# A change to a kernel

A Trainium2 kernel in Tile for eight cores. Each change is traced through the code before it is run; then its result is given, and at the end why.

## The inputs

From the reference program:

~~~python
kernel_name = 'mk_adj_resnorm_d4_adj_r2_e7fe7d'
~~~

The reference program's inputs, by name, type and shape, before any split over the cores:

~~~text
x: bfloat16 [2048, 256]
adj: bfloat16 [2048, 2048]
L0_gnn_W_sa: bfloat16 [256, 256]
L0_gnn_a_sa: bfloat16 [1, 512]
L0_gnn_W_gcnb: bfloat16 [256, 256]
L0_gnn_b_gcnb: bfloat16 [256]
L0_gnn_Wa: bfloat16 [1, 512]
L0_gnn_ba: bfloat16 [1]
L0_gnn_Wb: bfloat16 [1, 512]
L0_gnn_bb: bfloat16 [1]
L1_gnn_W: bfloat16 [8, 256, 32]
L1_gnn_b: bfloat16 [8, 32]
L2_gnn_W: bfloat16 [256, 256]
L2_gnn_b: bfloat16 [256]
L3_gnn_W: bfloat16 [256, 256]
L3_gnn_b: bfloat16 [256]
~~~

## The kernel

This version passes the check below.

~~~python
from concourse import bass, mybir
from concourse.masks import make_identity
BF = mybir.dt.bfloat16
F32 = mybir.dt.float32
ALU = mybir.AluOpType
ACT = mybir.ActivationFunctionType
C8 = ("core_a", "core_b", "hbm")
EPS = 1e-5
CC = 0.01 / 0.99
def input_shard_spec():
    return {"x": (C8, None), "adj": (C8, None)}
def kernel(tc, ins, outs):
    nc = tc.nc
    out = outs[0]
    groups = [list(range(8))]
    with tc.sbuf_pool(name="sb", bufs=1) as sb, tc.psum_pool(name="ps", bufs=1) as ps:
        xg0 = sb.tile([128, 8, 2, 256], BF, name="xg0")
        srg = sb.tile([128, 8, 2], F32, name="srg")
        xg = [[sb.tile([128, 8, 256], BF, name=f"xg_{l}_{t}") for t in range(2)] for l in range(4)]
        shared = [xg0[:], srg[:]] + [a[:] for p in xg for a in p]
        x_own = sb.tile([128, 2, 256], BF, name="x_own")
        nc.scalar.dma_start(out=x_own[:], in_=ins["x"][:].rearrange("(t p) d -> p t d", p=128))
        wsa = sb.tile([128, 2, 256], BF, name="wsa")
        nc.scalar.dma_start(out=wsa[:], in_=ins["L0_gnn_W_sa"][:].rearrange("(h p) e -> p h e", p=128))
        a_b = sb.tile([128, 512], BF, name="a_b")
        nc.scalar.dma_start(out=a_b[:], in_=ins["L0_gnn_a_sa"][:][0, :].partition_broadcast(128))
        adjn = [sb.tile([128, 2, 512], BF, name=f"adjn{g}") for g in range(4)]
        adj_v =ins["adj"][:].rearrange("(t p) m -> p t m", p=128)
        for g in range(4):
            nc.sync.dma_start(out=adjn[g][:], in_=adj_v[:, :, g * 512 : (g + 1) * 512])
        wrow = sb.tile([8, 128], BF, name="wrow")
        nc.scalar.dma_start(out=wrow[0:4, :], in_=ins["L0_gnn_Wa"][:].rearrange("o (k p) -> (o k) p", p=128))
        nc.scalar.dma_start(out=wrow[4:8, :], in_=ins["L0_gnn_Wb"][:].rearrange("o (k p) -> (o k) p", p=128))
        bab = sb.tile([128, 2], BF, name="bab")
        nc.scalar.dma_start(out=bab[:, 0:1], in_=ins["L0_gnn_ba"][:].partition_broadcast(128))
        nc.scalar.dma_start(out=bab[:, 1:2], in_=ins["L0_gnn_bb"][:].partition_broadcast(128))
        wg = sb.tile([128, 2, 258], BF, name="wg")
        nc.scalar.dma_start(out=wg[:, :, 0:256], in_=ins["L0_gnn_W_gcnb"][:].rearrange("(h p) e -> p h e", p=128))
        bg = sb.tile([1, 256], BF, name="bg")
        nc.scalar.dma_start(out=bg[:], in_=ins["L0_gnn_b_gcnb"][:].unsqueeze(0))
        w1 = sb.tile([128, 2, 8, 32], BF, name="w1")
        for h in range(2):
            nc.sync.dma_start(out=w1[:, h], in_=ins["L1_gnn_W"][:].rearrange("h (k p) e -> k p h e", p=128)[h])
        w2n = sb.tile([128, 2, 256], BF, name="w2n")
        nc.sync.dma_start(out=w2n[:], in_=ins["L2_gnn_W"][:].rearrange("(h p) e -> p h e", p=128))
        w3n = sb.tile([128, 2, 256], BF, name="w3n")
        nc.sync.dma_start(out=w3n[:], in_=ins["L3_gnn_W"][:].rearrange("(h p) e -> p h e", p=128))
        b1 = sb.tile([128, 256], BF, name="b1")
        nc.sync.dma_start(out=b1[:], in_=ins["L1_gnn_b"][:].rearrange("h e -> (h e)").partition_broadcast(128))
        b2 = sb.tile([128, 256], BF, name="b2")
        nc.sync.dma_start(out=b2[:], in_=ins["L2_gnn_b"][:].partition_broadcast(128))
        b3 = sb.tile([128, 256], BF, name="b3")
        nc.sync.dma_start(out=b3[:], in_=ins["L3_gnn_b"][:].partition_broadcast(128))
        ident = sb.tile([128, 128], BF, name="ident")
        make_identity(nc, ident[:])
        ones = sb.tile([128, 128], BF, name="ones")
        nc.vector.memset(ones[:], 1.0)
        mhalf = sb.tile([128, 2], F32, name="mhalf")
        nc.vector.memset(mhalf[:], -0.5)
        with tc.collective(replica_groups=groups, shared_outs=shared, sems=10) as cc:
            sems = list(cc.sems)
            def bcast(i, dst, src, pat):
                return cc.remote_dma_broadcast_einops(dst, src, remote_sem=sems[i], repeat=pat)
            def arrive(i, inc, dst):
                cc.wait_inc(sems[i], inc, acquire=[dst])
            inc = bcast(0, xg0[:], x_own[:], "R p t d -> S p R t d")
            arrive(0, inc, xg0[:])
            xT_ps = ps.tile([128, 2, 256], BF, name="xT_ps", tag="tp", bufs=2)
            for t in range(2):
                for h in range(2):
                    nc.tensor.transpose(xT_ps[:, h, t * 128 : (t + 1) * 128], x_own[:, t, h * 128 : (h + 1) * 128], ident[:])
            xT = sb.tile([128, 2, 256], BF, name="xT")
            nc.scalar.copy(xT[:], xT_ps[:])
            vf = sb.tile([128, 2, 2], F32, name="vf")
            junk = sb.tile([128, 256], F32, name="junk")
            for h in range(2):
                for s in range(2):
                    nc.vector.scalar_tensor_tensor(
                        out=junk[:], in0=wsa[:, h, :], scalar=1.0, in1=a_b[:, (1 - s) * 256 : (2 - s) * 256],
                        op0=ALU.mult, op1=ALU.mult, accum_out=vf[:, h, s : s + 1],
                    )
            wr_ps = ps.tile([128, 8], BF, name="wr_ps", tag="tp", bufs=2)
            nc.tensor.transpose(wr_ps[:], wrow[:], ident[0:8, 0:8])
            vc = sb.tile([128, 2, 4], BF, name="vc")
            nc.vector.tensor_copy(vc[:, :, 0:2], vf[:])
            nc.vector.tensor_copy(vc[:, 0, 2:4], wr_ps[:].rearrange("p (w k) -> p k w", w=2)[:, 2])
            nc.vector.tensor_copy(vc[:, 1, 2:4], wr_ps[:].rearrange("p (w k) -> p k w", w=2)[:, 3])
            nc.vector.tensor_copy(wg[:, 0, 256:258], wr_ps[:].rearrange("p (w k) -> p k w", w=2)[:, 0])
            nc.vector.tensor_copy(wg[:, 1, 256:258], wr_ps[:].rearrange("p (w k) -> p k w", w=2)[:, 1])
            vl = sb.tile([128, 2, 128], BF, name="vl")
            for h in range(2):
                nc.vector.tensor_scalar(vl[:, h, :], ones[:], vf[:, h, 1:2], None, op0=ALU.mult)
            sm_ps = ps.tile([128, 2, 4], F32, name="sm_ps", tag="y", bufs=3)
            k = 0
            for t in range(2):
                for h in range(2):
                    nc.tensor.matmul(sm_ps[:, t, :], lhsT=xT[:, h, t * 128 : (t + 1) * 128], rhs=vc[:, h, :], start=(k == 0), stop=(k == 3), skip_group_check=True)
                    k += 1
            sm = sb.tile([128, 2, 4], F32, name="sm")
            nc.vector.tensor_copy(sm[:], sm_ps[:])
            sr = sb.tile([128, 2], F32, name="sr")
            nc.vector.tensor_copy(sr[:], sm[:, :, 0])
            inc = bcast(1, srg[:], sr[:], "R p t -> S p R t")
            arrive(1, inc, srg[:])
            sl_ps = ps.tile([128, 256], F32, name="sl_ps", tag="y", bufs=3)
            for h in range(2):
                nc.tensor.matmul(sl_ps[:], lhsT=vl[:, h, :], rhs=xT[:, h, :], start=(h == 0), stop=(h == 1))
            sl = sb.tile([128, 256], F32, name="sl")
            nc.vector.tensor_copy(sl[:], sl_ps[:])
            epn = sb.tile([128, 2], F32, name="epn")
            nc.scalar.activation(epn[:], sm[:, :, 1], ACT.Exp, scale=0.01)
            nc.vector.tensor_scalar(epn[:], epn[:], EPS, None, op0=ALU.mult)
            aT = sb.tile([128, 16, 256], BF, name="aT")
            mT = sb.tile([128, 16, 256], BF, name="mT")
            for g in range(4):
                tp = ps.tile([128, 4, 256], BF, name="tp", tag="tp", bufs=2)
                for j in range(4):
                    for t in range(2):
                        nc.tensor.transpose(tp[:, j, t * 128 : (t + 1) * 128], adjn[g][:, t, j * 128 : (j + 1) * 128], ident[:])
                nc.scalar.copy(aT[:, g * 4 : g * 4 + 4, :], tp[:])
                nc.vector.tensor_scalar(mT[:, g * 4 : g * 4 + 4, :], tp[:], 0.0, None, op0=ALU.not_equal)
            sc1 = sb.tile([128, 8, 2], F32, name="sc1")
            sc2 = sb.tile([128, 8, 2], F32, name="sc2")
            nc.vector.tensor_scalar(sc1[:], srg[:], 1.0 + CC, None, op0=ALU.mult)
            nc.vector.tensor_scalar(sc2[:], srg[:], CC, None, op0=ALU.mult)
            eT = sb.tile([128, 16, 256], BF, name="eT")
            for g in range(4):
                w = sb.tile([128, 4, 256], F32, name="w", tag="w", bufs=2)
                for j in range(4):
                    kk = g * 4 + j
                    nc.vector.tensor_scalar(
                        w[:, j, :], sl[:], sc1[:, kk // 2, kk % 2 : kk % 2 + 1], sc2[:, kk // 2, kk % 2 : kk % 2 + 1],
                        op0=ALU.add, op1=ALU.max,
                    )
                ex = sb.tile([128, 4, 256], BF, name="ex", tag="ex", bufs=2)
                nc.scalar.activation(ex[:], w[:], ACT.Exp, scale=-0.99)
                nc.vector.tensor_tensor(eT[:, g * 4 : g * 4 + 4, :], ex[:], mT[:, g * 4 : g * 4 + 4, :], op=ALU.mult)
            def spmm(t, lhs, rhs_t):
                acc = ps.tile([128, 2, 128], F32, name="acc", tag="acc", bufs=3)
                first = True
                for kk in range(16):
                    for h in range(2):
                        nc.tensor.matmul(
                            acc[:, h, :], lhsT=lhs(kk)[:, h * 128 : (h + 1) * 128], rhs=rhs_t[:, kk, t * 128 : (t + 1) * 128],
                            start=first, stop=(kk == 15 and h == 1), skip_group_check=True,
                        )
                        first = False
                s = sb.tile([128, 2, 128], BF, name="accs", tag="accs", bufs=3)
                nc.vector.tensor_copy(s[:, 0], acc[:, 0])
                nc.scalar.copy(s[:, 1], acc[:, 1])
                return s
            def norm(src, eps_ap, dst, post=None):
                st = sb.tile([128, 6], F32, name="st", tag="st", bufs=4)
                nc.vector.bn_stats(st[:], src)
                mv = sb.tile([128, 2], F32, name="mv", tag="mv", bufs=4)
                nc.vector.bn_aggr(mv[:], st[:])
                rs = sb.tile([128, 1], F32, name="rs", tag="rs", bufs=4)
                nc.vector.tensor_scalar(rs[:], mv[:, 1:2], eps_ap, None, op0=ALU.add)
                nc.gpsimd.tensor_tensor(rs[:], rs[:], mhalf[:, 0:1], op=ALU.pow)
                if post is not None:
                    rs2 = sb.tile([128, 1], F32, name="rs2", tag="rs2", bufs=4)
                    nc.vector.tensor_tensor(rs2[:], rs[:], post[0], op=ALU.mult)
                    nc.vector.tensor_scalar(post[1], src, mv[:, 0:1], rs2[:], op0=ALU.subtract, op1=ALU.mult)
                nc.vector.tensor_scalar(dst, src, mv[:, 0:1], rs[:], op0=ALU.subtract, op1=ALU.mult)
            lhs0 = lambda kk: xg0[:, kk // 2, kk % 2, :]
            tb = sb.tile([128, 2, 256], F32, name="tb")
            att = sb.tile([128, 2, 2], F32, name="att")
            cst = sb.tile([128, 2, 2], F32, name="cst")
            tab = sb.tile([128, 2, 2], F32, name="tab")
            babf = sb.tile([128, 2], F32, name="babf")
            nc.vector.tensor_copy(babf[:], bab[:])
            for t in range(2):
                nc.vector.tensor_tensor(tab[:, t, :], sm[:, t, 2:4], babf[:], op=ALU.add)
            for t in range(2):
                s = spmm(t, lhs0, aT)
                yb = ps.tile([128, 258], F32, name="yb", tag="y", bufs=3)
                for h in range(2):
                    nc.tensor.matmul(yb[:], lhsT=s[:, h, :], rhs=wg[:, h, :], start=(h == 0), stop=False, skip_group_check=True)
                nc.tensor.matmul(yb[:, 0:256], lhsT=ones[0:1, :], rhs=bg[:], start=False, stop=True, skip_group_check=True)
                nc.vector.tensor_tensor(cst[:, t, :], yb[:, 256:258], tab[:, t, :], op=ALU.add)
                nc.scalar.activation(att[:, t, :], cst[:, t, :], ACT.Tanh, scale=0.5)
                nc.vector.tensor_scalar(cst[:, t, :], att[:, t, :], 0.5, 0.5, op0=ALU.mult, op1=ALU.add)
                nc.scalar.activation(tb[:, t, :], yb[:, 0:256], ACT.Copy, scale=cst[:, t, 1:2])
            y0 = [sb.tile([128, 256], BF, name=f"y0_{t}") for t in range(2)]
            for t in range(2):
                dn = ps.tile([128, 1], F32, name="dn", tag="y", bufs=3)
                for kk in range(16):
                    nc.tensor.matmul(dn[:], lhsT=eT[:, kk, t * 128 : (t + 1) * 128], rhs=ones[:, 0:1], start=(kk == 0), stop=(kk == 15))
                ca = sb.tile([128, 1], F32, name="ca", tag="ca", bufs=2)
                nc.vector.tensor_tensor(ca[:], dn[:], epn[:, t : t + 1], op=ALU.add)
                nc.vector.reciprocal(ca[:], ca[:])
                nc.vector.tensor_tensor(ca[:], ca[:], cst[:, t, 0:1], op=ALU.mult)
                s = spmm(t, lhs0, eT)
                ya = ps.tile([128, 256], F32, name="ya", tag="y", bufs=3)
                for h in range(2):
                    nc.tensor.matmul(ya[:], lhsT=s[:, h, :], rhs=wsa[:, h, :], start=(h == 0), stop=(h == 1))
                z = sb.tile([128, 256], F32, name="z", tag="z", bufs=2)
                nc.vector.scalar_tensor_tensor(out=z[:], in0=ya[:], scalar=ca[:], in1=tb[:, t, :], op0=ALU.mult, op1=ALU.add)
                th = sb.tile([128, 256], F32, name="th", tag="th", bufs=2)
                nc.scalar.activation(th[:], z[:], ACT.Tanh, scale=0.5)
                u = sb.tile([128, 256], F32, name="u", tag="u", bufs=2)
                nc.vector.scalar_tensor_tensor(out=u[:], in0=th[:], scalar=0.5, in1=x_own[:, t, :], op0=ALU.mult, op1=ALU.add)
                norm(u[:], EPS, y0[t][:])
                inc = bcast(2 + t, xg[0][t][:], y0[t][:], "R p d -> S p R d")
                arrive(2 + t, inc, xg[0][t][:])
            dg_ps = ps.tile([128, 2], F32, name="dg_ps", tag="y", bufs=3)
            for t in range(2):
                for kk in range(16):
                    nc.tensor.matmul(
                        dg_ps[:, t : t + 1], lhsT=aT[:, kk, t * 128 : (t + 1) * 128], rhs=ones[:, 0:1],
                        start=(t == 0 and kk == 0), stop=(t == 1 and kk == 15), skip_group_check=True,
                    )
            deg = sb.tile([128, 2], F32, name="deg")
            nc.vector.tensor_copy(deg[:], dg_ps[:])
            dis = sb.tile([128, 2], F32, name="dis")
            degp = sb.tile([128, 2], F32, name="degp")
            nc.vector.tensor_scalar(degp[:], deg[:], 1e-8, None, op0=ALU.add)
            nc.gpsimd.tensor_tensor(dis[:], degp[:], mhalf[:], op=ALU.pow)
            sqd = sb.tile([128, 2], F32, name="sqd")
            nc.vector.tensor_tensor(sqd[:], degp[:], dis[:], op=ALU.mult)
            epd = sb.tile([128, 2], F32, name="epd")
            nc.vector.tensor_scalar(epd[:], deg[:], 1e-8, EPS, op0=ALU.add, op1=ALU.mult)
            wT = []
            for i, wn in enumerate((w2n, w3n)):
                wp = ps.tile([128, 2, 256], BF, name="wp", tag="tp", bufs=2)
                for oh in range(2):
                    for ih in range(2):
                        nc.tensor.transpose(wp[:, ih, oh * 128 : (oh + 1) * 128], wn[:, oh, ih * 128 : (ih + 1) * 128], ident[:])
                wt = sb.tile([128, 2, 256], BF, name=f"wT{i}")
                nc.vector.tensor_copy(wt[:], wp[:])
                wT.append(wt)
            prev = y0
            for l in range(1, 4):
                cur = xg[l - 1]
                lhs = lambda kk: cur[kk // 8][:, kk % 8, :]
                nxt = [sb.tile([128, 256], BF, name=f"y{l}_{t}") for t in range(2)]
                for t in range(2):
                    r = sb.tile([128, 256], BF, name="r", tag="r", bufs=2)
                    if l == 1:
                        nc.gpsimd.tensor_tensor(r[:], prev[t][:], b1[:], op=ALU.add)
                    elif l == 2:
                        nc.vector.scalar_tensor_tensor(out=r[:], in0=b2[:], scalar=deg[:, t : t + 1], in1=prev[t][:], op0=ALU.mult, op1=ALU.add)
                    else:
                        r3 = sb.tile([128, 256], F32, name="r3", tag="r3", bufs=2)
                        nc.gpsimd.tensor_tensor(r3[:], prev[t][:], b3[:], op=ALU.add)
                        nc.vector.tensor_scalar(r[:], r3[:], sqd[:, t : t + 1], None, op0=ALU.mult)
                    y = ps.tile([128, 256], F32, name="y", tag="y", bufs=3)
                    nc.tensor.matmul(y[:], lhsT=ident[:], rhs=r[:], start=True, stop=False, skip_group_check=True)
                    acc = ps.tile([128, 2, 128], F32, name="acc", tag="acc", bufs=3)
                    for kk in range(16):
                        c = (kk % 8) * 2 + kk // 8
                        for h in range(2):
                            nc.tensor.matmul(
                                acc[:, h, :], lhsT=lhs(kk)[:, h * 128 : (h + 1) * 128], rhs=aT[:, c, t * 128 : (t + 1) * 128],
                                start=(kk == 0 and h == 0), stop=(kk == 15 and h == 1), skip_group_check=True,
                            )
                    s = sb.tile([128, 2, 128], BF, name="accs", tag="accs", bufs=3)
                    nc.vector.tensor_copy(s[:, 0], acc[:, 0])
                    nc.scalar.copy(s[:, 1], acc[:, 1])
                    for h in range(2):
                        rhs = w1[:, h].rearrange("p h e -> p (h e)") if l == 1 else wT[l - 2][:, h, :]
                        nc.tensor.matmul(y[:], lhsT=s[:, h, :], rhs=rhs, start=False, stop=(h == 1), skip_group_check=True)
                    if l == 2:
                        snd = sb.tile([128, 256], BF, name=f"snd{t}")
                        norm(y[:], EPS, nxt[t][:], post=(dis[:, t : t + 1], snd[:]))
                    else:
                        norm(y[:], EPS if l == 1 else epd[:, t : t + 1], nxt[t][:])
                        snd = nxt[t]
                    inc = bcast(2 + 2 * l + t, xg[l][t][:], snd[:], "R p d -> S p R d")
                    arrive(2 + 2 * l + t, inc, xg[l][t][:])
                prev = nxt
        ov = out.rearrange("(r t p) d -> t p r d", t=2, p=128)
        for t in range(2):
            nc.sync.dma_start(out=ov[t], in_=xg[3][t][:])
~~~

## The check

Each version is built for the chip and then run in the instruction-level simulator with its race detector on. The run must end, and the outputs must be finite and agree with the reference within bounds. A version can fail by a data race, a semaphore race, a deadlock, NaN or inf, wrong values, a read of memory that it has not written, or a refusal by the build. The simulator fills memory that was never written with NaN and refuses most reads of bytes that still belong to an earlier tile. Tile gives a tile its slot at its first write; tiles of one tag take their slots in the order in which the code first writes them, while other ready work may be reordered; a deadlock over slots is found when the kernel is built.

## Change 1, to the kernel above

~~~diff
--- before.py
+++ after.py
@@ -4,6 +4,7 @@
 F32 = mybir.dt.float32
 ALU = mybir.AluOpType
 ACT = mybir.ActivationFunctionType
+ENG = mybir.EngineType
 C8 = ("core_a", "core_b", "hbm")
 EPS = 1e-5
 CC = 0.01 / 0.99
@@ -11,263 +12,330 @@
     return {"x": (C8, None), "adj": (C8, None)}
 def kernel(tc, ins, outs):
     nc = tc.nc
+    ins = {k: v[:] for k, v in ins.items()}
     out = outs[0]
     groups = [list(range(8))]
     with tc.sbuf_pool(name="sb", bufs=1) as sb, tc.psum_pool(name="ps", bufs=1) as ps:
-        xg0 = sb.tile([128, 8, 2, 256], BF, name="xg0")
-        srg = sb.tile([128, 8, 2], F32, name="srg")
-        xg = [[sb.tile([128, 8, 256], BF, name=f"xg_{l}_{t}") for t in range(2)] for l in range(4)]
-        shared = [xg0[:], srg[:]] + [a[:] for p in xg for a in p]
-        x_own = sb.tile([128, 2, 256], BF, name="x_own")
-        nc.scalar.dma_start(out=x_own[:], in_=ins["x"][:].rearrange("(t p) d -> p t d", p=128))
-        wsa = sb.tile([128, 2, 256], BF, name="wsa")
-        nc.scalar.dma_start(out=wsa[:], in_=ins["L0_gnn_W_sa"][:].rearrange("(h p) e -> p h e", p=128))
-        a_b = sb.tile([128, 512], BF, name="a_b")
-        nc.scalar.dma_start(out=a_b[:], in_=ins["L0_gnn_a_sa"][:][0, :].partition_broadcast(128))
-        adjn = [sb.tile([128, 2, 512], BF, name=f"adjn{g}") for g in range(4)]
-        adj_v =ins["adj"][:].rearrange("(t p) m -> p t m", p=128)
+        def S(shape, dt, name, **kw):
+            return sb.tile(shape, dt, name=name, **kw)
+        xg0 = [S([128, 8, 256], BF, f"xg0_{t}") for t in range(2)]
+        srg = S([128, 8, 4], F32, "srg")
+        xg = [[S([128, 8, 256], BF, f"xg_{l}_{t}") for t in range(2)] for l in range(4)]
+        shared = [a[:] for a in xg0] + [srg[:]] + [a[:] for p in xg for a in p]
+        ones = S([128, 512], BF, "ones")
+        nc.vector.memset(ones[:], 1.0)
+        epst = S([128, 1], F32, "epst")
+        nc.vector.memset(epst[:], EPS)
+        dge = S([128, 1], F32, "dge")
+        nc.vector.memset(dge[:], 1e-8)
+        mhalf = S([128, 1], F32, "mhalf")
+        nc.vector.memset(mhalf[:], -0.5)
+        x_own = S([128, 2, 256], BF, "x_own")
+        nc.sync.dma_start(out=x_own[:], in_=ins["x"].rearrange("(t p) d -> p t d", p=128))
+        a_row = S([1, 512], BF, "a_row")
+        nc.scalar.dma_start(out=a_row[:], in_=ins["L0_gnn_a_sa"])
+        wsa = S([128, 2, 256], BF, "wsa")
+        nc.sync.dma_start(out=wsa[:], in_=ins["L0_gnn_W_sa"].rearrange("(h p) e -> p h e", p=128))
+        wrow = S([8, 128], BF, "wrow")
+        nc.scalar.dma_start(out=wrow[0:4, :], in_=ins["L0_gnn_Wa"].rearrange("o (k p) -> (o k) p", p=128))
+        nc.scalar.dma_start(out=wrow[4:8, :], in_=ins["L0_gnn_Wb"].rearrange("o (k p) -> (o k) p", p=128))
+        adjn = [S([128, 2, 512], BF, f"adjn{g}") for g in range(4)]
+        adj_v = ins["adj"].rearrange("(t p) m -> p t m", p=128)
         for g in range(4):
             nc.sync.dma_start(out=adjn[g][:], in_=adj_v[:, :, g * 512 : (g + 1) * 512])
-        wrow = sb.tile([8, 128], BF, name="wrow")
-        nc.scalar.dma_start(out=wrow[0:4, :], in_=ins["L0_gnn_Wa"][:].rearrange("o (k p) -> (o k) p", p=128))
-        nc.scalar.dma_start(out=wrow[4:8, :], in_=ins["L0_gnn_Wb"][:].rearrange("o (k p) -> (o k) p", p=128))
-        bab = sb.tile([128, 2], BF, name="bab")
-        nc.scalar.dma_start(out=bab[:, 0:1], in_=ins["L0_gnn_ba"][:].partition_broadcast(128))
-        nc.scalar.dma_start(out=bab[:, 1:2], in_=ins["L0_gnn_bb"][:].partition_broadcast(128))
-        wg = sb.tile([128, 2, 258], BF, name="wg")
-        nc.scalar.dma_start(out=wg[:, :, 0:256], in_=ins["L0_gnn_W_gcnb"][:].rearrange("(h p) e -> p h e", p=128))
-        bg = sb.tile([1, 256], BF, name="bg")
-        nc.scalar.dma_start(out=bg[:], in_=ins["L0_gnn_b_gcnb"][:].unsqueeze(0))
-        w1 = sb.tile([128, 2, 8, 32], BF, name="w1")
-        for h in range(2):
-            nc.sync.dma_start(out=w1[:, h], in_=ins["L1_gnn_W"][:].rearrange("h (k p) e -> k p h e", p=128)[h])
-        w2n = sb.tile([128, 2, 256], BF, name="w2n")
-        nc.sync.dma_start(out=w2n[:], in_=ins["L2_gnn_W"][:].rearrange("(h p) e -> p h e", p=128))
-        w3n = sb.tile([128, 2, 256], BF, name="w3n")
-        nc.sync.dma_start(out=w3n[:], in_=ins["L3_gnn_W"][:].rearrange("(h p) e -> p h e", p=128))
-        b1 = sb.tile([128, 256], BF, name="b1")
-        nc.sync.dma_start(out=b1[:], in_=ins["L1_gnn_b"][:].rearrange("h e -> (h e)").partition_broadcast(128))
-        b2 = sb.tile([128, 256], BF, name="b2")
-        nc.sync.dma_start(out=b2[:], in_=ins["L2_gnn_b"][:].partition_broadcast(128))
-        b3 = sb.tile([128, 256], BF, name="b3")
-        nc.sync.dma_start(out=b3[:], in_=ins["L3_gnn_b"][:].partition_broadcast(128))
-        ident = sb.tile([128, 128], BF, name="ident")
+        bab = S([128, 2], BF, "bab")
+        wg = S([128, 2, 258], BF, "wg")
+        bg = S([1, 256], BF, "bg")
+        nc.sync.dma_start(out=wg[:, :, 0:256], in_=ins["L0_gnn_W_gcnb"].rearrange("(h p) e -> p h e", p=128))
+        nc.sync.dma_start(out=bg[:], in_=ins["L0_gnn_b_gcnb"].unsqueeze(0))
+        nc.sync.dma_start(out=bab[:, 0:1], in_=ins["L0_gnn_ba"].partition_broadcast(128))
+        nc.sync.dma_start(out=bab[:, 1:2], in_=ins["L0_gnn_bb"].partition_broadcast(128))
+        ident = S([128, 128], BF, "ident")
         make_identity(nc, ident[:])
-        ones = sb.tile([128, 128], BF, name="ones")
-        nc.vector.memset(ones[:], 1.0)
-        mhalf = sb.tile([128, 2], F32, name="mhalf")
-        nc.vector.memset(mhalf[:], -0.5)
-        with tc.collective(replica_groups=groups, shared_outs=shared, sems=10) as cc:
+        EN = {ENG.PE, ENG.DVE, ENG.Activation, ENG.Pool}
+        with tc.collective(replica_groups=groups, shared_outs=shared, sems=11) as cc, tc.manual_schedule(engines=EN):
             sems = list(cc.sems)
             def bcast(i, dst, src, pat):
-                return cc.remote_dma_broadcast_einops(dst, src, remote_sem=sems[i], repeat=pat)
-            def arrive(i, inc, dst):
+                inc = cc.remote_dma_broadcast_einops(dst, src, remote_sem=sems[i], repeat=pat)
                 cc.wait_inc(sems[i], inc, acquire=[dst])
-            inc = bcast(0, xg0[:], x_own[:], "R p t d -> S p R t d")
-            arrive(0, inc, xg0[:])
-            xT_ps = ps.tile([128, 2, 256], BF, name="xT_ps", tag="tp", bufs=2)
+            dmy = ps.tile([128, 512], F32, name="dmy", tag="dmy", bufs=1)
+            def warm(n):
+                for _ in range(n):
+                    nc.tensor.matmul(dmy[:], lhsT=ones[:, 0:128], rhs=ones[:], start=True, stop=True, skip_group_check=True)
+            def PT(shape, dt, name, tag, bufs):
+                return ps.tile(shape, dt, name=name, tag=tag, bufs=bufs)
+            warm(6)
+            a_ps = PT([128, 512], F32, "a_ps", "y", 2)
+            nc.tensor.matmul(a_ps[:], lhsT=ones[0:1, 0:128], rhs=a_row[:], start=True, stop=True)
+            xT_ps = PT([128, 2, 256], BF, "xT_ps", "tp", 2)
             for t in range(2):
                 for h in range(2):
                     nc.tensor.transpose(xT_ps[:, h, t * 128 : (t + 1) * 128], x_own[:, t, h * 128 : (h + 1) * 128], ident[:])
-            xT = sb.tile([128, 2, 256], BF, name="xT")
-            nc.scalar.copy(xT[:], xT_ps[:])
-            vf = sb.tile([128, 2, 2], F32, name="vf")
-            junk = sb.tile([128, 256], F32, name="junk")
-            for h in range(2):
-                for s in range(2):
+            xT = S([128, 2, 256], BF, "xT")
+            nc.vector.tensor_copy(xT[:], xT_ps[:])
+            vf = S([128, 2, 2], F32, "vf")
+            junk = S([128, 256], F32, "junk")
+            vc = S([128, 2, 2], BF, "vc")
+            vl = S([128, 2, 128], BF, "vl")
+            def vec(s):
+                for h in range(2):
                     nc.vector.scalar_tensor_tensor(
-                        out=junk[:], in0=wsa[:, h, :], scalar=1.0, in1=a_b[:, (1 - s) * 256 : (2 - s) * 256],
+                        out=junk[:], in0=wsa[:, h, :], scalar=1.0, in1=a_ps[:, (1 - s) * 256 : (2 - s) * 256],
                         op0=ALU.mult, op1=ALU.mult, accum_out=vf[:, h, s : s + 1],
                     )
-            wr_ps = ps.tile([128, 8], BF, name="wr_ps", tag="tp", bufs=2)
-            nc.tensor.transpose(wr_ps[:], wrow[:], ident[0:8, 0:8])
-            vc = sb.tile([128, 2, 4], BF, name="vc")
-            nc.vector.tensor_copy(vc[:, :, 0:2], vf[:])
-            nc.vector.tensor_copy(vc[:, 0, 2:4], wr_ps[:].rearrange("p (w k) -> p k w", w=2)[:, 2])
-            nc.vector.tensor_copy(vc[:, 1, 2:4], wr_ps[:].rearrange("p (w k) -> p k w", w=2)[:, 3])
-            nc.vector.tensor_copy(wg[:, 0, 256:258], wr_ps[:].rearrange("p (w k) -> p k w", w=2)[:, 0])
-            nc.vector.tensor_copy(wg[:, 1, 256:258], wr_ps[:].rearrange("p (w k) -> p k w", w=2)[:, 1])
-            vl = sb.tile([128, 2, 128], BF, name="vl")
+            vec(0)
+            nc.vector.tensor_scalar(vc[:, :, 0:1], vf[:, :, 0:1], 1.0, None, op0=ALU.mult)
+            sr_ps = PT([128, 2], F32, "sr_ps", "y", 2)
+            k = 0
+            for t in range(2):
+                for h in range(2):
+                    nc.tensor.matmul(sr_ps[:, t : t + 1], lhsT=xT[:, h, t * 128 : (t + 1) * 128], rhs=vc[:, h, 0:1], start=(k == 0), stop=(k == 3), skip_group_check=True)
+                    k += 1
+            sr = S([128, 2, 2], F32, "sr")
+            nc.vector.tensor_scalar(sr[:, 0, :], sr_ps[:], 1.0 + CC, None, op0=ALU.mult)
+            nc.vector.tensor_scalar(sr[:, 1, :], sr_ps[:], CC, None, op0=ALU.mult)
+            bcast(0, srg[:], sr[:].rearrange("p a t -> p (a t)"), "R p f -> S p R f")
+            for t in range(2):
+                bcast(1 + t, xg0[t][:], x_own[:, t, :], "R p d -> S p R d")
+            vec(1)
             for h in range(2):
-                nc.vector.tensor_scalar(vl[:, h, :], ones[:], vf[:, h, 1:2], None, op0=ALU.mult)
-            sm_ps = ps.tile([128, 2, 4], F32, name="sm_ps", tag="y", bufs=3)
-            k = 0
-            for t in range(2):
-                for h in range(2):
-                    nc.tensor.matmul(sm_ps[:, t, :], lhsT=xT[:, h, t * 128 : (t + 1) * 128], rhs=vc[:, h, :], start=(k == 0), stop=(k == 3), skip_group_check=True)
-                    k += 1
-            sm = sb.tile([128, 2, 4], F32, name="sm")
-            nc.vector.tensor_copy(sm[:], sm_ps[:])
-            sr = sb.tile([128, 2], F32, name="sr")
-            nc.vector.tensor_copy(sr[:], sm[:, :, 0])
-            inc = bcast(1, srg[:], sr[:], "R p t -> S p R t")
-            arrive(1, inc, srg[:])
-            sl_ps = ps.tile([128, 256], F32, name="sl_ps", tag="y", bufs=3)
+                nc.vector.tensor_scalar(vl[:, h, :], ones[:, 0:128], vf[:, h, 1:2], None, op0=ALU.mult)
+            sl_ps = PT([128, 256], F32, "sl_ps", "y", 2)
             for h in range(2):
                 nc.tensor.matmul(sl_ps[:], lhsT=vl[:, h, :], rhs=xT[:, h, :], start=(h == 0), stop=(h == 1))
-            sl = sb.tile([128, 256], F32, name="sl")
+            sl = S([128, 256], F32, "sl")
             nc.vector.tensor_copy(sl[:], sl_ps[:])
-            epn = sb.tile([128, 2], F32, name="epn")
-            nc.scalar.activation(epn[:], sm[:, :, 1], ACT.Exp, scale=0.01)
-            nc.vector.tensor_scalar(epn[:], epn[:], EPS, None, op0=ALU.mult)
-            aT = sb.tile([128, 16, 256], BF, name="aT")
-            mT = sb.tile([128, 16, 256], BF, name="mT")
+            aT = S([128, 16, 256], BF, "aT")
+            mT = S([128, 16, 256], BF, "mT")
             for g in range(4):
-                tp = ps.tile([128, 4, 256], BF, name="tp", tag="tp", bufs=2)
+                tp = PT([128, 4, 256], BF, "tp", "tp", 2)
                 for j in range(4):
                     for t in range(2):
                         nc.tensor.transpose(tp[:, j, t * 128 : (t + 1) * 128], adjn[g][:, t, j * 128 : (j + 1) * 128], ident[:])
                 nc.scalar.copy(aT[:, g * 4 : g * 4 + 4, :], tp[:])
                 nc.vector.tensor_scalar(mT[:, g * 4 : g * 4 + 4, :], tp[:], 0.0, None, op0=ALU.not_equal)
-            sc1 = sb.tile([128, 8, 2], F32, name="sc1")
-            sc2 = sb.tile([128, 8, 2], F32, name="sc2")
-            nc.vector.tensor_scalar(sc1[:], srg[:], 1.0 + CC, None, op0=ALU.mult)
-            nc.vector.tensor_scalar(sc2[:], srg[:], CC, None, op0=ALU.mult)
-            eT = sb.tile([128, 16, 256], BF, name="eT")
-            for g in range(4):
-                w = sb.tile([128, 4, 256], F32, name="w", tag="w", bufs=2)
+            wr_ps = PT([128, 8], BF, "wr_ps", "tp", 2)
+            nc.tensor.transpose(wr_ps[:], wrow[:], ident[0:8, 0:8])
+            wv = wr_ps[:].rearrange("p (w k) -> p k w", w=2)
+            vx = S([128, 2, 3], BF, "vx")
+            for h in range(2):
+                nc.vector.tensor_copy(vx[:, h, 0:2], wv[:, 2 + h])
+                nc.vector.tensor_copy(wg[:, h, 256:258], wv[:, h])
+                nc.vector.tensor_copy(vx[:, h, 2:3], vf[:, h, 1:2])
+            sm_ps = PT([128, 2, 3], F32, "sm_ps", "y", 2)
+            k = 0
+            for t in range(2):
+                for h in range(2):
+                    nc.tensor.matmul(sm_ps[:, t, :], lhsT=xT[:, h, t * 128 : (t + 1) * 128], rhs=vx[:, h, :], start=(k == 0), stop=(k == 3), skip_group_check=True)
+                    k += 1
+            tab = S([128, 2, 2], F32, "tab")
+            epn = S([128, 2], F32, "epn")
+            eT = S([128, 16, 256], BF, "eT")
+            wt_ = [S([128, 4, 256], F32, f"w{g}") for g in range(2)]
+            ex_ = [S([128, 4, 256], BF, f"ex{g}") for g in range(2)]
+            def e_add(g):
+                w = wt_[g % 2]
                 for j in range(4):
                     kk = g * 4 + j
-                    nc.vector.tensor_scalar(
-                        w[:, j, :], sl[:], sc1[:, kk // 2, kk % 2 : kk % 2 + 1], sc2[:, kk // 2, kk % 2 : kk % 2 + 1],
-                        op0=ALU.add, op1=ALU.max,
-                    )
-                ex = sb.tile([128, 4, 256], BF, name="ex", tag="ex", bufs=2)
-                nc.scalar.activation(ex[:], w[:], ACT.Exp, scale=-0.99)
-                nc.vector.tensor_tensor(eT[:, g * 4 : g * 4 + 4, :], ex[:], mT[:, g * 4 : g * 4 + 4, :], op=ALU.mult)
-            def spmm(t, lhs, rhs_t):
-                acc = ps.tile([128, 2, 128], F32, name="acc", tag="acc", bufs=3)
-                first = True
-                for kk in range(16):
+                    r, t = kk // 2, kk % 2
+                    nc.vector.tensor_scalar(w[:, j, :], sl[:], srg[:, r, t : t + 1], srg[:, r, 2 + t : 3 + t], op0=ALU.add, op1=ALU.max)
+                nc.scalar.activation(ex_[g % 2][:], w[:], ACT.Exp, scale=-0.99)
+            def e_mul(g):
+                nc.vector.tensor_tensor(eT[:, g * 4 : g * 4 + 4, :], ex_[g % 2][:], mT[:, g * 4 : g * 4 + 4, :], op=ALU.mult)
+            e_add(0)
+            e_add(1)
+            e_mul(0)
+            e_add(2)
+            e_mul(1)
+            nc.vector.tensor_tensor(tab[:], sm_ps[:, :, 0:2], bab[:].unsqueeze(1).to_broadcast([128, 2, 2]), op=ALU.add)
+            nc.scalar.activation(epn[:], sm_ps[:, :, 2], ACT.Exp, scale=0.01)
+            e_add(3)
+            e_mul(2)
+            e_mul(3)
+            nc.vector.tensor_scalar(epn[:], epn[:], EPS, None, op0=ALU.mult)
+            def mm(acc, lhs, rhsT, t, ks, first, last):
+                for i, (kk, c) in enumerate(ks):
                     for h in range(2):
                         nc.tensor.matmul(
-                            acc[:, h, :], lhsT=lhs(kk)[:, h * 128 : (h + 1) * 128], rhs=rhs_t[:, kk, t * 128 : (t + 1) * 128],
-                            start=first, stop=(kk == 15 and h == 1), skip_group_check=True,
+                            acc[:, h * 128 : (h + 1) * 128], lhsT=lhs(kk)[:, h * 128 : (h + 1) * 128], rhs=rhsT[:, c, t * 128 : (t + 1) * 128],
+                            start=(first and i == 0 and h == 0), stop=(last and i == len(ks) - 1 and h == 1), skip_group_check=True,
                         )
-                        first = False
-                s = sb.tile([128, 2, 128], BF, name="accs", tag="accs", bufs=3)
-                nc.vector.tensor_copy(s[:, 0], acc[:, 0])
-                nc.scalar.copy(s[:, 1], acc[:, 1])
+            KS = [[(t2 * 8 + r, r * 2 + t2) for r in range(8)] for t2 in range(2)]
+            def evac(eng, acc, name):
+                s = S([128, 256], BF, name, tag="accs", bufs=4)
+                if eng == 0:
+                    nc.vector.tensor_copy(s[:], acc[:, 0:256])
+                else:
+                    nc.scalar.copy(s[:], acc[:, 0:256])
                 return s
-            def norm(src, eps_ap, dst, post=None):
-                st = sb.tile([128, 6], F32, name="st", tag="st", bufs=4)
-                nc.vector.bn_stats(st[:], src)
-                mv = sb.tile([128, 2], F32, name="mv", tag="mv", bufs=4)
-                nc.vector.bn_aggr(mv[:], st[:])
-                rs = sb.tile([128, 1], F32, name="rs", tag="rs", bufs=4)
-                nc.vector.tensor_scalar(rs[:], mv[:, 1:2], eps_ap, None, op0=ALU.add)
-                nc.gpsimd.tensor_tensor(rs[:], rs[:], mhalf[:, 0:1], op=ALU.pow)
-                if post is not None:
-                    rs2 = sb.tile([128, 1], F32, name="rs2", tag="rs2", bufs=4)
-                    nc.vector.tensor_tensor(rs2[:], rs[:], post[0], op=ALU.mult)
-                    nc.vector.tensor_scalar(post[1], src, mv[:, 0:1], rs2[:], op0=ALU.subtract, op1=ALU.mult)
-                nc.vector.tensor_scalar(dst, src, mv[:, 0:1], rs[:], op0=ALU.subtract, op1=ALU.mult)
-            lhs0 = lambda kk: xg0[:, kk // 2, kk % 2, :]
-            tb = sb.tile([128, 2, 256], F32, name="tb")
-            att = sb.tile([128, 2, 2], F32, name="att")
-            cst = sb.tile([128, 2, 2], F32, name="cst")
-            tab = sb.tile([128, 2, 2], F32, name="tab")
-            babf = sb.tile([128, 2], F32, name="babf")
-            nc.vector.tensor_copy(babf[:], bab[:])
-            for t in range(2):
-                nc.vector.tensor_tensor(tab[:, t, :], sm[:, t, 2:4], babf[:], op=ALU.add)
-            for t in range(2):
-                s = spmm(t, lhs0, aT)
-                yb = ps.tile([128, 258], F32, name="yb", tag="y", bufs=3)
-                for h in range(2):
-                    nc.tensor.matmul(yb[:], lhsT=s[:, h, :], rhs=wg[:, h, :], start=(h == 0), stop=False, skip_group_check=True)
-                nc.tensor.matmul(yb[:, 0:256], lhsT=ones[0:1, :], rhs=bg[:], start=False, stop=True, skip_group_check=True)
-                nc.vector.tensor_tensor(cst[:, t, :], yb[:, 256:258], tab[:, t, :], op=ALU.add)
+            lhs0 = lambda kk: xg0[kk // 8][:, kk % 8, :]
+            warm(8)
+            accA = [PT([128, 264], F32, f"accA{t}", "acc", 3) for t in range(2)]
+            for t2 in range(2):
+                for t in range(2):
+                    mm(accA[t], lhs0, aT, t, KS[t2], t2 == 0, t2 == 1)
+            sA = [evac(1, accA[t], f"sA{t}") for t in range(2)]
+            tb = S([128, 2, 256], F32, "tb")
+            att = S([128, 2, 2], F32, "att")
+            cst = S([128, 2, 2], F32, "cst")
+            yb = [None, None]
+            def post_a(t):
+                yb[t] = PT([128, 258], F32, f"yb{t}", "y", 2)
+                for h in range(2):
+                    nc.tensor.matmul(yb[t][:], lhsT=sA[t][:, h * 128 : (h + 1) * 128], rhs=wg[:, h, :], start=(h == 0), stop=False, skip_group_check=True)
+                nc.tensor.matmul(yb[t][:, 0:256], lhsT=ones[0:1, 0:128], rhs=bg[:], start=False, stop=True, skip_group_check=True)
+                nc.vector.tensor_tensor(cst[:, t, :], yb[t][:, 256:258], tab[:, t, :], op=ALU.add)
                 nc.scalar.activation(att[:, t, :], cst[:, t, :], ACT.Tanh, scale=0.5)
                 nc.vector.tensor_scalar(cst[:, t, :], att[:, t, :], 0.5, 0.5, op0=ALU.mult, op1=ALU.add)
-                nc.scalar.activation(tb[:, t, :], yb[:, 0:256], ACT.Copy, scale=cst[:, t, 1:2])
-            y0 = [sb.tile([128, 256], BF, name=f"y0_{t}") for t in range(2)]
-            for t in range(2):
-                dn = ps.tile([128, 1], F32, name="dn", tag="y", bufs=3)
-                for kk in range(16):
-                    nc.tensor.matmul(dn[:], lhsT=eT[:, kk, t * 128 : (t + 1) * 128], rhs=ones[:, 0:1], start=(kk == 0), stop=(kk == 15))
-                ca = sb.tile([128, 1], F32, name="ca", tag="ca", bufs=2)
-                nc.vector.tensor_tensor(ca[:], dn[:], epn[:, t : t + 1], op=ALU.add)
-                nc.vector.reciprocal(ca[:], ca[:])
-                nc.vector.tensor_tensor(ca[:], ca[:], cst[:, t, 0:1], op=ALU.mult)
-                s = spmm(t, lhs0, eT)
-                ya = ps.tile([128, 256], F32, name="ya", tag="y", bufs=3)
-                for h in range(2):
-                    nc.tensor.matmul(ya[:], lhsT=s[:, h, :], rhs=wsa[:, h, :], start=(h == 0), stop=(h == 1))
-                z = sb.tile([128, 256], F32, name="z", tag="z", bufs=2)
-                nc.vector.scalar_tensor_tensor(out=z[:], in0=ya[:], scalar=ca[:], in1=tb[:, t, :], op0=ALU.mult, op1=ALU.add)
-                th = sb.tile([128, 256], F32, name="th", tag="th", bufs=2)
-                nc.scalar.activation(th[:], z[:], ACT.Tanh, scale=0.5)
-                u = sb.tile([128, 256], F32, name="u", tag="u", bufs=2)
-                nc.vector.scalar_tensor_tensor(out=u[:], in0=th[:], scalar=0.5, in1=x_own[:, t, :], op0=ALU.mult, op1=ALU.add)
-                norm(u[:], EPS, y0[t][:])
-                inc = bcast(2 + t, xg[0][t][:], y0[t][:], "R p d -> S p R d")
-                arrive(2 + t, inc, xg[0][t][:])
-            dg_ps = ps.tile([128, 2], F32, name="dg_ps", tag="y", bufs=3)
+                nc.scalar.activation(tb[:, t, :], yb[t][:, 0:256], ACT.Copy, scale=cst[:, t, 1:2])
+            accE = [None, None]
+            def den(t, ks):
+                for kk, c in ks:
+                    nc.tensor.matmul(accE[t][:, 256:257], lhsT=eT[:, c, t * 128 : (t + 1) * 128], rhs=ones[:, 0:1], start=False, stop=False, skip_group_check=True)
+            KA = KS[0] + KS[1]
+            accE[0] = PT([128, 264], F32, "accE0", "acc", 3)
+            mm(accE[0], lhs0, eT, 0, KA[:8], True, False)
+            post_a(0)
+            post_a(1)
+            den(0, KA)
+            mm(accE[0], lhs0, eT, 0, KA[8:], False, True)
+            sE = [None, None]
+            sE[0] = evac(0, accE[0], "sE0")
+            accE[1] = PT([128, 264], F32, "accE1", "acc", 3)
+            mm(accE[1], lhs0, eT, 1, KA[:8], True, False)
+            ya = [None, None]
+            z = [S([128, 256], F32, f"z{t}") for t in range(2)]
+            th = [S([128, 256], F32, f"th{t}") for t in range(2)]
+            ca = [S([128, 1], F32, f"ca{t}") for t in range(2)]
+            y0 = [S([128, 256], BF, f"y0_{t}") for t in range(2)]
+            mv0 = [S([128, 2], F32, f"mv0_{t}") for t in range(2)]
+            def post_e(t):
+                ya[t] = PT([128, 256], F32, f"ya{t}", "y", 2)
+                for h in range(2):
+                    nc.tensor.matmul(ya[t][:], lhsT=sE[t][:, h * 128 : (h + 1) * 128], rhs=wsa[:, h, :], start=(h == 0), stop=(h == 1))
+                nc.vector.tensor_tensor(ca[t][:], accE[t][:, 256:257], epn[:, t : t + 1], op=ALU.add)
+                nc.vector.reciprocal(ca[t][:], ca[t][:])
+                nc.vector.tensor_tensor(ca[t][:], ca[t][:], cst[:, t, 0:1], op=ALU.mult)
+                nc.vector.scalar_tensor_tensor(out=z[t][:], in0=ya[t][:], scalar=ca[t][:], in1=tb[:, t, :], op0=ALU.mult, op1=ALU.add)
+                nc.scalar.activation(th[t][:], z[t][:], ACT.Tanh, scale=0.5)
+            def ln0(t):
+                u = z[t]
+                nc.vector.scalar_tensor_tensor(out=u[:], in0=th[t][:], scalar=0.5, in1=x_own[:, t, :], op0=ALU.mult, op1=ALU.add)
+                st = S([128, 6], F32, f"st0_{t}")
+                nc.vector.bn_stats(st[:], u[:])
+                nc.vector.bn_aggr(mv0[t][:], st[:])
+                nc.vector.tensor_scalar(mv0[t][:, 1:2], mv0[t][:, 1:2], EPS, None, op0=ALU.add)
+                rs = S([128, 1], F32, f"rs0_{t}")
+                nc.gpsimd.tensor_tensor(rs[:], mv0[t][:, 1:2], mhalf[:], op=ALU.pow)
+                return rs
+            def fin0(t, rs):
+                nc.vector.tensor_scalar(y0[t][:], z[t][:], mv0[t][:, 0:1], rs[:], op0=ALU.subtract, op1=ALU.mult)
+            post_e(0)
+            mm(accE[1], lhs0, eT, 1, KA[8:], False, True)
+            den(1, KA)
+            rs0 = ln0(0)
+            sE[1] = evac(1, accE[1], "sE1")
+            fin0(0, rs0)
+            bcast(3, xg[0][0][:], y0[0][:], "R p d -> S p R d")
+            post_e(1)
+            rs1 = ln0(1)
+            fin0(1, rs1)
+            bcast(4, xg[0][1][:], y0[1][:], "R p d -> S p R d")
+            w1 = S([128, 2, 256], BF, "w1")
+            for h in range(2):
+                nc.sync.dma_start(out=w1[:, h].rearrange("p (h e) -> p h e", h=8), in_=ins["L1_gnn_W"].rearrange("h (k p) e -> k p h e", p=128)[h])
+            w2n = S([128, 2, 256], BF, "w2n")
+            nc.sync.dma_start(out=w2n[:], in_=ins["L2_gnn_W"].rearrange("(h p) e -> p h e", p=128))
+            w3n = S([128, 2, 256], BF, "w3n")
+            nc.sync.dma_start(out=w3n[:], in_=ins["L3_gnn_W"].rearrange("(h p) e -> p h e", p=128))
+            b1 = S([128, 256], BF, "b1")
+            nc.sync.dma_start(out=b1[:], in_=ins["L1_gnn_b"].rearrange("h e -> (h e)").partition_broadcast(128))
+            b2 = S([128, 256], BF, "b2")
+            nc.sync.dma_start(out=b2[:], in_=ins["L2_gnn_b"].partition_broadcast(128))
+            b3 = S([128, 256], BF, "b3")
+            nc.sync.dma_start(out=b3[:], in_=ins["L3_gnn_b"].partition_broadcast(128))
+            dg_ps = PT([128, 2], F32, "dg_ps", "tp", 2)
             for t in range(2):
                 for kk in range(16):
                     nc.tensor.matmul(
                         dg_ps[:, t : t + 1], lhsT=aT[:, kk, t * 128 : (t + 1) * 128], rhs=ones[:, 0:1],
                         start=(t == 0 and kk == 0), stop=(t == 1 and kk == 15), skip_group_check=True,
                     )
-            deg = sb.tile([128, 2], F32, name="deg")
+            lnd = S([128, 2], F32, "lnd")
+            nc.scalar.activation(lnd[:], dg_ps[:], ACT.Ln, bias=dge[:])
+            sqd = S([128, 2], F32, "sqd")
+            nc.scalar.activation(sqd[:], lnd[:], ACT.Exp, scale=0.5)
+            nc.vector.tensor_scalar(lnd[:], lnd[:], -0.5, None, op0=ALU.mult)
+            epd = S([128, 2], F32, "epd")
+            deg = S([128, 2], F32, "deg")
             nc.vector.tensor_copy(deg[:], dg_ps[:])
-            dis = sb.tile([128, 2], F32, name="dis")
-            degp = sb.tile([128, 2], F32, name="degp")
-            nc.vector.tensor_scalar(degp[:], deg[:], 1e-8, None, op0=ALU.add)
-            nc.gpsimd.tensor_tensor(dis[:], degp[:], mhalf[:], op=ALU.pow)
-            sqd = sb.tile([128, 2], F32, name="sqd")
-            nc.vector.tensor_tensor(sqd[:], degp[:], dis[:], op=ALU.mult)
-            epd = sb.tile([128, 2], F32, name="epd")
             nc.vector.tensor_scalar(epd[:], deg[:], 1e-8, EPS, op0=ALU.add, op1=ALU.mult)
             wT = []
             for i, wn in enumerate((w2n, w3n)):
-                wp = ps.tile([128, 2, 256], BF, name="wp", tag="tp", bufs=2)
+                wp = PT([128, 2, 256], BF, "wp", "tp", 2)
                 for oh in range(2):
                     for ih in range(2):
                         nc.tensor.transpose(wp[:, ih, oh * 128 : (oh + 1) * 128], wn[:, oh, ih * 128 : (ih + 1) * 128], ident[:])
-                wt = sb.tile([128, 2, 256], BF, name=f"wT{i}")
+                wt = S([128, 2, 256], BF, f"wT{i}")
                 nc.vector.tensor_copy(wt[:], wp[:])
                 wT.append(wt)
             prev = y0
             for l in range(1, 4):
                 cur = xg[l - 1]
                 lhs = lambda kk: cur[kk // 8][:, kk % 8, :]
-                nxt = [sb.tile([128, 256], BF, name=f"y{l}_{t}") for t in range(2)]
+                nxt = [S([128, 256], BF, f"y{l}_{t}") for t in range(2)]
+                snd = nxt if l != 2 else [S([128, 256], BF, f"snd{t}") for t in range(2)]
+                rr = [S([128, 256], BF, f"r{l}_{t}") for t in range(2)]
+                y = [PT([128, 256], F32, f"yy{l}_{t}", "y", 2) for t in range(2)]
+                acc = [PT([128, 264], F32, f"acc{l}_{t}", "acc", 3) for t in range(2)]
                 for t in range(2):
-                    r = sb.tile([128, 256], BF, name="r", tag="r", bufs=2)
                     if l == 1:
-                        nc.gpsimd.tensor_tensor(r[:], prev[t][:], b1[:], op=ALU.add)
+                        nc.gpsimd.tensor_tensor(rr[t][:], prev[t][:], b1[:], op=ALU.add)
                     elif l == 2:
-                        nc.vector.scalar_tensor_tensor(out=r[:], in0=b2[:], scalar=deg[:, t : t + 1], in1=prev[t][:], op0=ALU.mult, op1=ALU.add)
+                        nc.vector.scalar_tensor_tensor(out=rr[t][:], in0=b2[:], scalar=deg[:, t : t + 1], in1=prev[t][:], op0=ALU.mult, op1=ALU.add)
                     else:
-                        r3 = sb.tile([128, 256], F32, name="r3", tag="r3", bufs=2)
+                        r3 = S([128, 256], F32, f"r3f_{t}")
                         nc.gpsimd.tensor_tensor(r3[:], prev[t][:], b3[:], op=ALU.add)
-                        nc.vector.tensor_scalar(r[:], r3[:], sqd[:, t : t + 1], None, op0=ALU.mult)
-                    y = ps.tile([128, 256], F32, name="y", tag="y", bufs=3)
-                    nc.tensor.matmul(y[:], lhsT=ident[:], rhs=r[:], start=True, stop=False, skip_group_check=True)
-                    acc = ps.tile([128, 2, 128], F32, name="acc", tag="acc", bufs=3)
-                    for kk in range(16):
-                        c = (kk % 8) * 2 + kk // 8
-                        for h in range(2):
-                            nc.tensor.matmul(
-                                acc[:, h, :], lhsT=lhs(kk)[:, h * 128 : (h + 1) * 128], rhs=aT[:, c, t * 128 : (t + 1) * 128],
-                                start=(kk == 0 and h == 0), stop=(kk == 15 and h == 1), skip_group_check=True,
-                            )
-                    s = sb.tile([128, 2, 128], BF, name="accs", tag="accs", bufs=3)
-                    nc.vector.tensor_copy(s[:, 0], acc[:, 0])
-                    nc.scalar.copy(s[:, 1], acc[:, 1])
+                        nc.vector.tensor_scalar(rr[t][:], r3[:], sqd[:, t : t + 1], None, op0=ALU.mult)
+                warm(10)
+                mm(acc[0], lhs, aT, 0, KS[0], True, False)
+                mm(acc[1], lhs, aT, 1, KS[0], True, False)
+                for t in range(2):
+                    nc.tensor.matmul(y[t][:], lhsT=ident[:], rhs=rr[t][:], start=True, stop=False, skip_group_check=True)
+                def wmm(t, s):
                     for h in range(2):
-                        rhs = w1[:, h].rearrange("p h e -> p (h e)") if l == 1 else wT[l - 2][:, h, :]
-                        nc.tensor.matmul(y[:], lhsT=s[:, h, :], rhs=rhs, start=False, stop=(h == 1), skip_group_check=True)
+                        rhs = w1[:, h, :] if l == 1 else wT[l - 2][:, h, :]
+                        nc.tensor.matmul(y[t][:], lhsT=s[:, h * 128 : (h + 1) * 128], rhs=rhs, start=False, stop=(h == 1), skip_group_check=True)
+                def norm(t):
+                    st = S([128, 6], F32, f"st{l}_{t}")
+                    mv = S([128, 2], F32, f"mv{l}_{t}")
+                    lv = S([128, 1], F32, f"lv{l}_{t}")
+                    rs = S([128, 1], F32, f"rs{l}_{t}")
+                    nc.vector.bn_stats(st[:], y[t][:])
+                    nc.vector.bn_aggr(mv[:], st[:])
+                    nc.scalar.activation(lv[:], mv[:, 1:2], ACT.Ln, bias=epst[:] if l < 3 else epd[:, t : t + 1])
                     if l == 2:
-                        snd = sb.tile([128, 256], BF, name=f"snd{t}")
-                        norm(y[:], EPS, nxt[t][:], post=(dis[:, t : t + 1], snd[:]))
+                        rs2 = S([128, 1], F32, f"rs2_{t}")
+                        nc.scalar.activation(rs2[:], lv[:], ACT.Exp, scale=-0.5, bias=lnd[:, t : t + 1])
+                        nc.scalar.activation(rs[:], lv[:], ACT.Exp, scale=-0.5)
+                        nc.vector.tensor_scalar(snd[t][:], y[t][:], mv[:, 0:1], rs2[:], op0=ALU.subtract, op1=ALU.mult)
                     else:
-                        norm(y[:], EPS if l == 1 else epd[:, t : t + 1], nxt[t][:])
-                        snd = nxt[t]
-                    inc = bcast(2 + 2 * l + t, xg[l][t][:], snd[:], "R p d -> S p R d")
-                    arrive(2 + 2 * l + t, inc, xg[l][t][:])
+                        nc.scalar.activation(rs[:], lv[:], ACT.Exp, scale=-0.5)
+                    bc = lambda: bcast(3 + 2 * l + t, xg[l][t][:], snd[t][:], "R p d -> S p R d")
+                    if l == 2:
+                        bc()
+                    nc.vector.tensor_scalar(nxt[t][:], y[t][:], mv[:, 0:1], rs[:], op0=ALU.subtract, op1=ALU.mult)
+                    if l != 2:
+                        bc()
+                mm(acc[0], lhs, aT, 0, KS[1], False, True)
+                s0 = evac(0, acc[0], f"s{l}_0")
+                mm(acc[1], lhs, aT, 1, KS[1][:5], False, False)
+                wmm(0, s0)
+                mm(acc[1], lhs, aT, 1, KS[1][5:], False, True)
+                s1 = evac(1, acc[1], f"s{l}_1")
+                norm(0)
+                wmm(1, s1)
+                norm(1)
                 prev = nxt
         ov = out.rearrange("(r t p) d -> t p r d", t=2, p=128)
         for t in range(2):
~~~

### Trace

1. Hunks in order.
- `ENG` is added, `ins` becomes a dict of access patterns, and helper `S` is added.
- `xg0` splits into two tiles, and `srg` grows to [128, 8, 4].
- Constants `ones` [128,512], `epst`, `dge` and `mhalf` [128,1] appear. `a_row` replaces `a_b`. Layer 1–3 weight loads move later.
- `sems=11`, and `tc.manual_schedule` covers four engines. `bcast` now also waits.
- PSUM: `dmy` 1, `y` 2, `tp` 2, `acc` 3.
- Scores use `sr_ps`, `vx` and `sm_ps`. The exp stage uses `e_add`/`e_mul`.
- Layer 0 is interleaved (`mm`, `den`, `post_a`, `post_e`, `ln0`), and the denominator sits in column 256 of `accE`.
- Degrees and norms move to `ACT.Ln`/`ACT.Exp`. Layers 1–3 interleave both halves.

2. PSUM space. `tp` [128,4,256] bf16 is 2048 bytes, `dmy` is 2048, `a_ps` is 2048, `acc` [128,264] fp32 is 1056. Each fits one bank, and 1+2+2+3 = 8 banks, exactly the number available.

3. Do the two `y` slots form a cycle in the fixed engine order? First writes run a_ps, sr_ps, sl_ps, sm_ps, yb0, yb1, ya0, ya1, yy1_0, and so on. `sl_ps` needs one slot free, and its operand `vl` needs `vec(1)`, by which both `sr_ps` and `a_ps` have had their last read. `yb1` needs `sm_ps` free, whose readers `tab` and `epn` stand before the layer 0 matmuls. `ya0` needs `yb0`, read by `cst` and by the Copy into `tb`, both issued earlier. `yy2_0` needs `yy1_0`, last read by the `nxt` line of the previous layer. Every release precedes its taker.

4. The other tags. `acc`: accA0, accA1, accE0, then `accE1` takes accA0 after `sA0`; `acc1_0` takes accA1; `acc1_1` takes accE0 after `ca[0]` reads column 256; `acc2_0` takes accE1. `tp`: xT_ps, four tp, wr_ps, dg_ps, two wp; the second wp waits for `lnd` and `deg`, which do not need it. `accs` has four: `s1_0` replaces `sA0`, already consumed by `post_a(0)`. No wait points forward.

5. Do column 256 sums start on stale data? `mm(accE[0], ..., True, False)` starts at i=0, h=0 and clears the bank's bits; h=1 finds clear bits and overwrites. `den` uses `start=False` on column 256, whose bit is also clear, so its first product overwrites and 15 more add. For t=1 `den` follows the `stop=True` matmul; the Trainium skill's PSUM page says the last flag has no observable effect, so the bits remain usable. `sr_ps` has one start at k=0, and column 1 overwrites at k=2. The sums are right.

6. Bank sharing between engines. `sE[1]` is read by ScalarE while `ca[1]` is read by VectorE in the same bank; `sm_ps`, `tp` and `dg_ps` also have two readers. Tile serializes same-bank access by two engines, and manual order does not remove its semaphores. PE fills the other half's bank during evacuation. A `yb` bias matmul precedes its readers. No conflict remains unordered.

7. Index mapping. `KS` gives (t2*8+r, r*2+t2). Trips: (0,0), then (7,14), (8,1), last (15,15). `xg0[kk // 8][:, kk % 8, :]` holds rank r's half t2, and `aT` block r*2+t2 holds the same 128 nodes. `srg[:, r, t]` is (1+CC) times the score and `srg[:, r, 2+t]` is CC times it, because `p (a t)` puts a outer. That matches the old `sc1`/`sc2`.

8. Semaphores. Indices used are 0, 1, 2, 3, 4, then `3 + 2 * l + t`: 5,6; 7,8; 9,10. Eleven are used once each. Could a wait directly after a send block a peer? Every core sends index 3 before needing `rs1`, and index 5 before index 6; sending never depends on a later index. Each send source has its own tile and no later write. `snd` is written before `bc()` in layer 2, and `nxt` before it otherwise.

9. Name collisions: `wt_` creates "w0" and "w1", and later weights use "w1"; in layer 2 `rs` is "rs2_0" and so is `rs2`. If they share a one-slot tag, is there a hang? Weight `w1` is first written by a sync DMA after the last exp reading `wt_[1]`; nothing earlier needs that DMA. For the second pair, the slot comes at first write: ScalarE writes `rs2` first, VectorE reads it for `snd`, then `rs` is written and read for `nxt`. `snd` does not need `rs`, so sharing only serializes. Had `rs` been written first, `nxt` behind `snd` on VectorE would close a cycle; the printed order avoids it.

10. Operand legality. `scalar_tensor_tensor` reads `wsa` from SBUF and one PSUM input, `a_ps`. The `nc.gpsimd.tensor_tensor` calls read only `mv0`, `mhalf`, `prev`, `b1` and `b3`, all SBUF. `vc` column 1 is unwritten, but only `vc[:, h, 0:1]` is read. `acc` columns 257 to 263 are never read. `a_row` feeds a K=1 matmul with `ones[0:1, 0:128]`, an exact broadcast. `tab` adds one PSUM operand to a stride-zero view of `bab`.

11. Numbers. `vx` carries gate weights in 0:2 and vf in 2, matching `tab` and `epn`. `exp(-0.5*ln(var+eps))` equals the old power. `rs2` adds bias `lnd` after `lnd` is scaled by -0.5; `sqd` reads `lnd` first, and the in-place write waits for that read. A zero degree gives ln(1e-8), finite. ScalarE tables carry approximation error well below bf16 rounding.

12. In-place reuse. `u = z[t]` overwrites `z` after `th` read it. `ex_[0]` is overwritten by exp 2 only after `e_mul(0)`, which precedes `e_add(2)` on VectorE. `w0` is rewritten after exp 0 through its tracked dependency.

13. The riskiest new access is `rs` against `rs2` under the shared name "rs2_0"; it closes with `rs2`'s Exp printed before `rs`'s Exp. No fault follows from the printed lines, and the forecast is a pass. Residual risk lies in how the builder treats equal names and manual order.

Verdict before the run: it passes the check (chance of passing: 79 in 100).

### Result

The version passed the check.

## Why change 1 passed

A near version deadlocked:

~~~text
concourse.bass_interp.DeadlockException: Deadlock detected!
Tile r3_0_849 (needed by I-857, InstTensorScalarPtr from kernel.py::299) is waiting for a slot of tag 'r3_0' (without tag= or offset=, a tile's tag is its name) of pool 'sb' (bufs=1); all of that tag's slots are held by r3_0_855.
If the tiles on a line above must be live at the same time, raise bufs= for their tag or give some of them another tag.
Core 0, ins I-860, InstTensorScalarPtr from kernel.py::299 deadlocked waiting for instruction I-857, InstTensorScalarPtr from kernel.py::299 to start in instruction I-860
[cut]
~~~

From that version to this one:

~~~diff
--- before.py
+++ after.py
@@ -295,5 +295,5 @@
                         nc.vector.scalar_tensor_tensor(out=rr[t][:], in0=b2[:], scalar=deg[:, t : t + 1], in1=prev[t][:], op0=ALU.mult, op1=ALU.add)
                     else:
-                        r3 = S([128, 256], F32, f"r3_{t}")
+                        r3 = S([128, 256], F32, f"r3f_{t}")
                         nc.gpsimd.tensor_tensor(r3[:], prev[t][:], b3[:], op=ALU.add)
                         nc.vector.tensor_scalar(rr[t][:], r3[:], sqd[:, t : t + 1], None, op0=ALU.mult)
~~~

The rule is Tile's, confirmed by the message: without `tag=` or `offset=`, a tile's tag is its name, and pool `sb` gives each tag one slot (`bufs=1`) unless the tile passes its own `bufs=`, as `accs` does. `rr = [S([128, 256], BF, f"r{l}_{t}") ...]` is named `r3_0` and `r3_1` when l=3. In the near version, the fp32 temporary `f"r3_{t}"` took the same names.

The Pool add writes the temporary first, so it holds the slot. Then `nc.vector.tensor_scalar(rr[t][:], r3[:], ...)` must write `rr[0]` while reading that temporary. The slot frees only after this read, yet the write needs it first, so the instruction waits on itself. The message fits: `r3_0_849`, needed by I-857, is `rr[0]`, which line 299 writes; it waits for the slot held by `r3_0_855`, the temporary. I-860, from the same source line at t=1, waits behind it.

`f"r3f_{t}"` gives the temporary its own tag.

Two name collisions remain. `wt_[1]` and the layer 1 weight are both `w1`; the weight's DMA comes after the last Exp that reads `wt_[1]`, and nothing up to that Exp needs the DMA. `rs` and `rs2` are both `rs2_{t}` at l=2. It is harmless because `rs2` is written first and its only reader, the `snd` line, does not need `rs`. The `rs` Exp then takes the freed slot.

The pass is a simulator result; no chip run is shown.

The trace in hindsight. The forecast was right. Step 9 decided it: it read names as one-slot tags and closed `rs`/`rs2` by write order, and `w1` by its late DMA. It did not compare `f"r{l}_{t}"` at l=3 with `f"r3f_{t}"`, the pair one letter away from deadlock.

Step 6 is false in "`sE[1]` is read by ScalarE while `ca[1]` is read by VectorE in the same bank". Both engines read `accE[1]`: ScalarE columns 0 to 255, VectorE column 256. `sE[1]` and `ca[1]` are the SBUF results.

Step 8 is false in "Each send source has its own tile": sends 1 and 2 both read `x_own`, which is harmless because nothing writes it later. Step 1's "`bcast` now also waits" is too strong: here `cc.wait_inc` only declares the coming count and holds no engine, and later accesses of the buffer in `acquire=` wait for it. Step 1's line on norms holds for layers 1 to 3 only, since `ln0` still uses `ALU.pow` on Pool.

The result settles step 13's doubt about equal names and manual order for this build. Step 9's counterfactual, `rs` written first, was not run.

To carry over. When a change builds tile names from loop indices in a pool with `bufs=1`, expand every name and compare them all. For each equal pair, check that no instruction that still uses the first tile is itself the second tile's first write, needs that write, or stands on the same engine behind it or behind an instruction that needs it.
